# A change to a kernel

A Trainium2 kernel in Tile for eight cores. Each change is traced through the code before it is run; then its result is given, and at the end why.

## The inputs

From the reference program:

~~~python
kernel_name = 'mk_vit_tower_postln_d1_tok_img768_r4_c92eb0'
~~~

The reference program's inputs, by name, type and shape, before any split over the cores:

~~~text
x: bfloat16 [128, 3, 64, 64]
L0_tok_W: bfloat16 [768, 192]
L0_attn_w_q: bfloat16 [192, 768]
L0_attn_w_k: bfloat16 [192, 768]
L0_attn_w_v: bfloat16 [192, 768]
L0_attn_w_o: bfloat16 [768, 192]
L0_attn_b_o: bfloat16 [192]
L0_ffn_gate_w: bfloat16 [192, 16]
L0_ffn_gate_b: bfloat16 [16]
L0_ffn_fc1_w: bfloat16 [16, 192, 384]
L0_ffn_fc1_b: bfloat16 [16, 384]
L0_ffn_ln_w: bfloat16 [16, 384]
L0_ffn_ln_b: bfloat16 [16, 384]
L0_ffn_fc2_w: bfloat16 [16, 384, 192]
L0_ffn_fc2_b: bfloat16 [16, 192]
~~~

## The kernel

This version passes the check below.

~~~python
import concourse.bass as bass
import concourse.tile as tile
from concourse import mybir
from concourse.masks import make_identity
from concourse.libnrt import PhysicalAddress, get_dma_mask_from_physical, logical_to_physical_core_id
from concourse.kernels.custom_comms.operand import DstId, remote_transfer
BF = mybir.dt.bfloat16
F32 = mybir.dt.float32
ACT = mybir.ActivationFunctionType
OP = mybir.AluOpType
AX = mybir.AxisListType
EPS = 1e-5
ORDER = [0, 1] + list(range(6, 16)) + [2, 3, 4, 5]
NCOEF = 12
NE = 16
def input_shard_spec():
    return {"x": (("core_a", "core_b", "hbm"), None, None, None)}
def kernel(tc, ins, outs):
    nc = tc.nc
    ins = {k: v[tuple(slice(None) for _ in v.shape)] for k, v in ins.items()}
    x = ins["x"]
    out = outs[0][:, :, :]
    with (
        tc.sbuf_pool(name="sb", bufs=1) as sb,
        tc.psum_pool(name="ps", bufs=1) as ps,
        tc.manual_schedule(engines={mybir.EngineType.PE, mybir.EngineType.Pool, mybir.EngineType.DVE, mybir.EngineType.Activation}),
    ):
        cnt = [0]
        def S(shape, dt=BF, name=None):
            cnt[0] += 1
            n = name or f"s{cnt[0]}"
            return sb.tile(shape, dt, name=n, tag=n)
        def P(bank, shape, dt=F32):
            cnt[0] += 1
            n = f"p{cnt[0]}"
            return ps.tile(shape, dt, name=n, tag=n, offset=bank * 2048)
        x_sb = S([128, 3, 512], name="x_sb")
        W_sb = S([128, 2, 3, 192], name="W_sb")
        wq_sb = S([96, 2, 768], name="wq_sb")
        wk_sb = S([96, 2, 768], name="wk_sb")
        wv_sb = S([96, 2, 768], name="wv_sb")
        wo_sb = S([128, 6, 192], name="wo_sb")
        gw_sb = S([97, 2, NE], name="gw_sb")
        fc1_sb = S([97, 2, NE, 384], name="fc1_sb")
        fc2_sb = S([128, NE, 3, 192], name="fc2_sb")
        ln_sb = S([32, 384], name="ln_sb")
        bo_sb = S([128, 192], name="bo_sb")
        fb_sb = S([128, 192], name="fb_sb")
        cs_sb = S([128, 192], name="cs_sb")
        ident = S([128, 128], name="ident")
        xv = x.rearrange("b c (z p) w -> c b z (p w)", p=8)
        nc.sync.dma_start(out=x_sb[:, 0], in_=xv[0])
        nc.gpsimd.dma_start(out=x_sb[:, 1], in_=xv[1])
        nc.sync.dma_start(out=x_sb[:, 2], in_=xv[2])
        make_identity(nc, ident[:])
        nc.sync.dma_start(out=W_sb[:], in_=ins["L0_tok_W"].rearrange("(u q c) e -> q u c e", u=2, c=3))
        for t, n in ((wq_sb, "q"), (wk_sb, "k"), (wv_sb, "v")):
            nc.sync.dma_start(out=t[:], in_=ins["L0_attn_w_" + n].rearrange("(j p) n -> p j n", j=2))
        nc.gpsimd.dma_start(out=ln_sb[0:16], in_=ins["L0_ffn_ln_w"])
        nc.gpsimd.dma_start(out=ln_sb[16:32], in_=ins["L0_ffn_ln_b"])
        nc.vector.memset(bo_sb[:], 0.0)
        nc.vector.memset(fb_sb[:], 0.0)
        nc.gpsimd.dma_start(out=bo_sb[0:1], in_=ins["L0_attn_b_o"].unsqueeze(0))
        f2v = ins["L0_ffn_fc2_w"].rearrange("e (p k) d -> p e k d", k=3)
        f1v = ins["L0_ffn_fc1_w"].rearrange("e (j p) h -> p j e h", j=2)
        def load2(c):
            es = slice(c * 4, c * 4 + 4)
            nc.sync.dma_start(out=fc2_sb[:, es], in_=f2v[:, es])
        def load1(c):
            es = slice(c * 4, c * 4 + 4)
            for j in range(2):
                nc.sync.dma_start(out=fc1_sb[0:96, j, es], in_=f1v[:, j, es])
        load2(0)
        nc.sync.dma_start(out=wo_sb[:], in_=ins["L0_attn_w_o"].rearrange("(k p) n -> p k n", p=128))
        load2(1)
        load1(0)
        load2(2)
        load2(3)
        load1(1)
        load1(2)
        load1(3)
        warm = S([128, 512], name="warm")
        actw = S([128, 1], name="actw")
        mA = S([128, 128], name="mA")
        mB = S([128, 192], name="mB")
        nc.vector.memset(warm[:], 0.0)
        nc.scalar.activation(out=actw[:], in_=warm[:, 0:1], func=ACT.Exp)
        nc.gpsimd.dma_start(out=gw_sb[0:96], in_=ins["L0_ffn_gate_w"].rearrange("(j p) n -> p j n", j=2))
        nc.gpsimd.dma_start(out=gw_sb[96:97, 1], in_=ins["L0_ffn_gate_b"].unsqueeze(0))
        nc.gpsimd.dma_start(out=fb_sb[0:16], in_=ins["L0_ffn_fc2_b"])
        nc.gpsimd.dma_start(out=fc1_sb[96:97, 1], in_=ins["L0_ffn_fc1_b"].unsqueeze(0))
        nc.vector.memset(mA[:], 0.0)
        nc.vector.memset(mB[:], 0.0)
        mAv = mA[:].rearrange("p (a h c) -> p a h c", h=2, c=16)
        mBv = mB[:].rearrange("p (a h c) -> p a h c", h=2, c=16)
        nc.vector.memset(mAv[0:1, :, 0], 1.0)
        nc.vector.memset(mAv[32:33, :, 1], 1.0)
        nc.vector.memset(mBv[0:1, :, 1], -1e30)
        nc.vector.memset(mBv[32:33, :, 0], -1e30)
        mhalf = S([128, 2], F32, name="mhalf")
        nc.gpsimd.memset(mhalf[:], -0.5)
        onesq = S([128, 128], name="onesq")
        nc.gpsimd.memset(onesq[:], 1.0)
        lnZ = S([128, 3, 520], name="lnZ")
        nc.vector.memset(lnZ[:], 0.0)
        w2p = S([128, NE, 3, 194], name="w2p")
        nc.gpsimd.memset(w2p[:, :, :, 192:193], 1.0)
        h1T = S([97, 2, 256], name="h1T")
        nc.gpsimd.memset(h1T[96:97, :, :], 1.0)
        ge = S([128, 2, 20], F32, name="ge")
        g3 = S([128, 2, 8], F32, name="g3")
        comb = S([128, 2, NE], F32, name="comb")
        coef = S([128, 2, 128], name="coef")
        for i in range(5):
            nc.gpsimd.memset(ge[:, :, 15 + i:16 + i], -1.0 - i)
            nc.gpsimd.memset(g3[:, :, 3 + i:4 + i], -1.0 - i)
        nc.gpsimd.memset(comb[:, :, 0:1], 1.0)
        nc.gpsimd.memset(coef[:], 0.0)
        epst = S([128, 1], F32, name="epst")
        nc.gpsimd.memset(epst[:], EPS)
        every = S([128, 8, 384], name="every")
        sel = S([128, 128], name="sel")
        nc.vector.memset(sel[:], 0.0)
        nident = S([128, 128], name="nident")
        def sel_copy():
          nc.vector.tensor_scalar_mul(out=nident[:], in0=ident[:], scalar1=-1.0)
          nc.vector.tensor_copy(
            out=sel[0:16].rearrange("p (g s) -> p s g", s=32)[:, 8:12],
            in_=ident[0:16, 0:16].rearrange("p (i g) -> p i g", g=4),
        )
        def evac(i, out, in_):
            (nc.vector.tensor_copy if i % 2 == 0 else nc.scalar.copy)(out=out, in_=in_)
        def warmup(n, bank):
            pw = P(bank, [128, 512])
            for _ in range(n):
                nc.tensor.matmul(pw[:], warm[:, 0:128], warm[:], start=True, stop=True)
        warmup(5, 7)
        p_h0T = [P(6 + j, [96, 256]) for j in range(2)]
        p_sc = [P(4, [128, 2, 512]), P(6, [128, 2, 512])]
        def mask(hf):
            for i in range(2):
                nc.tensor.matmul(p_sc[hf][:, i, 0:192], mA[:], mB[:], start=True, stop=True)
        x2 = S([128, 3, 4, 128], name="x2")
        xT = S([128, 3, 2, 256], name="xT")
        def relayout(c):
            nc.vector.tensor_copy(
                out=x2[:, c].rearrange("k w (p v) -> k w p v", p=8),
                in_=x_sb[:, c, :].rearrange("k (p w v) -> k w p v", p=8, w=4),
            )
        def patch_t(c):
            for w2 in range(2):
                pt = P(2 * c + w2, [128, 2, 128], BF)
                for i in range(2):
                    nc.tensor.transpose(pt[:, i, :], x2[:, c, w2 * 2 + i], ident[:])
                evac(
                    w2,
                    xT[:, c].rearrange("q u (r w) -> q w r u", w=4)[:, w2 * 2:w2 * 2 + 2],
                    pt[:].rearrange("q w (r u) -> q w r u", u=2),
                )
        relayout(0)
        relayout(1)
        patch_t(0)
        relayout(2)
        patch_t(1)
        patch_t(2)
        sel_copy()
        nc.vector.memset(every[:, 0:4], 0.0)
        for c in range(3):
            for u in range(2):
                for j in range(2):
                    i = c * 2 + u
                    nc.tensor.matmul(
                        p_h0T[j][:], W_sb[:, u, c, j * 96:j * 96 + 96], xT[:, c, u], start=i == 0, stop=i == 5,
                        skip_group_check=True,
                    )
        h0T = S([96, 2, 256], name="h0T")
        for j in range(2):
            evac(j, h0T[:, j], p_h0T[j][:])
        nc.vector.memset(every[:, 4:8], 0.0)
        mask(0)
        p_ln = P(3, [128, 3, 32], BF)
        for k in range(3):
            nc.tensor.transpose(p_ln[:, k], ln_sb[:, k::3], ident[0:32, 0:32])
        lnT = S([128, 3, 16], F32, name="lnT")
        nc.scalar.copy(out=lnT[:], in_=p_ln[:, :, 0:16])
        lnZv = lnZ[:].rearrange("p k (i s) -> p k i s", s=130)[:, :, :, 0:128]
        lnZv = lnZv.rearrange("p k i (g q) -> p k i g q", q=32)
        for w in range(2):
            nc.scalar.copy(
                out=lnZv[:, :, :, :, w],
                in_=p_ln[:, :, w * 16:w * 16 + 16].rearrange("p k (i g) -> p k i g", g=4),
            )
        qk = S([128, 6, 2, 256], name="qk")
        def proj_qk(m, bank):
            pq = P(bank, [128, 2, 256])
            for i, w in enumerate((wq_sb, wk_sb)):
                for j in range(2):
                    nc.tensor.matmul(
                        pq[:, i], w[:, j, m * 128:m * 128 + 128], h0T[:, j], start=j == 0, stop=j == 1
                    )
            evac(0 if m in (1, 3) else 1, qk[:, m], pq[:])
        def scores(hf):
            for h in range(hf * 6, hf * 6 + 6):
                for t in range(2):
                    for g in range(4):
                        r = slice((h % 2) * 64, (h % 2) * 64 + 64)
                        cs = slice(t * 128 + g * 32, t * 128 + g * 32 + 32)
                        o = t * 96 + (h // 2 - hf * 3) * 32
                        nc.tensor.matmul(
                            p_sc[hf][g * 32:g * 32 + 32, h % 2, o:o + 32],
                            qk[r, h // 2, 0, cs], qk[r, h // 2, 1, cs],
                            start=False, stop=True, skip_group_check=True,
                        )
        mx = S([128, 2, 2, 6], name="mx")
        sm = S([128, 2, 2, 6], F32, name="sm")
        pe_ = S([128, 2, 2, 6, 32], name="pexp")
        pn = S([128, 2, 2, 6, 32], name="pnorm")
        pT = S([128, 2, 2, 6, 32], name="pT")
        def scv(hf):
            return p_sc[hf][:, :, 0:192].rearrange("p i (a k) -> p i a k", k=32)
        def sm_max(hf):
            nc.vector.tensor_reduce(out=mx[:, hf], in_=scv(hf), axis=AX.X, op=OP.max)
        def sm_sub(hf):
            for i in range(2):
                nc.tensor.matmul(
                    p_sc[hf][:, i, 0:192], nident[:], mx[:, hf, i].unsqueeze(2).to_broadcast([128, 6, 32]),
                    start=False, stop=True, skip_group_check=True,
                )
        def sm_exp(hf):
            nc.scalar.activation(out=pe_[:, hf], in_=scv(hf), func=ACT.Exp, scale=0.125)
        def sm_sum(hf):
            nc.vector.tensor_reduce(out=sm[:, hf], in_=pe_[:, hf], axis=AX.X, op=OP.add)
            nc.vector.reciprocal(out=sm[:, hf], in_=sm[:, hf])
        def sm_mul(hf, eng, ks=slice(0, 2)):
            eng.tensor_tensor(
                out=pn[:, hf, ks], in0=pe_[:, hf, ks],
                in1=sm[:, hf, ks].unsqueeze(3).to_broadcast([128, ks.stop - ks.start, 6, 32]), op=OP.mult,
            )
        def sm_t(hf):
            nc.vector.transpose(
                out=pT[:, hf].rearrange("p i a b -> p (i a b)"), in_=pn[:, hf].rearrange("p i a b -> p (i a b)")
            )
        v_sb = S([128, 2, 768], name="v_sb")
        def proj_v(t, hf, bank):
            pv = P(bank, [128, 384])
            for j in range(2):
                nc.tensor.matmul(
                    pv[:], h0T[:, j, t * 128:t * 128 + 128], wv_sb[:, j, hf * 384:hf * 384 + 384],
                    start=j == 0, stop=j == 1,
                )
            return t, hf, pv
        def keep_v(t, hf, pv):
            nc.scalar.copy(out=v_sb[:, t, hf * 384:hf * 384 + 384], in_=pv[:])
        def prep_w2(e, eng):
            if eng is nc.gpsimd:
                eng.tensor_tensor(
                    out=w2p[:, e, :, 0:192], in0=fc2_sb[:, e],
                    in1=lnT[:, :, e].unsqueeze(2).to_broadcast([128, 3, 192]), op=OP.mult,
                )
            else:
                for k in range(3):
                    eng.tensor_scalar_mul(out=w2p[:, e, k, 0:192], in0=fc2_sb[:, e, k], scalar1=lnT[:, k, e:e + 1])
        p_res = [P(2 + t, [128, 192]) for t in range(2)]
        def residual(t):
            nc.tensor.matmul(p_res[t][:], onesq[:], bo_sb[:], start=True, stop=False, skip_group_check=True)
            for i in range(6):
                c, u = divmod(i, 2)
                nc.tensor.matmul(
                    p_res[t][:], xT[:, c, u, t::2], W_sb[:, u, c, :], start=False, stop=False, skip_group_check=True
                )
        for m, bank in enumerate((0, 1, 2, 3, 0)):
            proj_qk(m, bank)
        for i, (w, bank) in enumerate(((wq_sb, 1), (wk_sb, 2))):
            pq = P(bank, [128, 256])
            for j in range(2):
                nc.tensor.matmul(pq[:], w[:, j, 640:768], h0T[:, j], start=j == 0, stop=j == 1)
            evac(1 - i, qk[:, 5, i], pq[:])
        scores(0)
        sm_max(0)
        mask(1)
        scores(1)
        sm_max(1)
        sm_sub(0)
        sm_exp(0)
        pv = [proj_v(0, 0, 0)]
        sm_sub(1)
        sm_exp(1)
        pv += [proj_v(1, 0, 1), proj_v(0, 1, 4), proj_v(1, 1, 5)]
        for p in pv:
            keep_v(*p)
        residual(0)
        residual(1)
        sm_sum(0)
        for e in (2, 3, 0):
            prep_w2(e, nc.gpsimd)
        sm_mul(0, nc.gpsimd)
        sm_sum(1)
        sm_mul(1, nc.gpsimd, slice(0, 1))
        sm_mul(1, nc.vector, slice(1, 2))
        sm_t(0)
        sm_t(1)
        nc.scalar.activation(out=actw[:], in_=epst[:], func=ACT.Sqrt)
        p_cs = P(7, [128, 192])
        def cs_rows(i):
            for k in range(3):
                for g in range(4):
                    e = 4 * i + g
                    nc.tensor.matmul(
                        p_cs[32 * g:32 * g + 32], lnZ[:, k, e * 32:e * 32 + 32], fc2_sb[:, e, k],
                        start=False, stop=i == 3 and k == 2, skip_group_check=True, tile_position=(0, 32 * g),
                    )
        mu = S([128, 4, 192], F32, name="mu")
        def centre(i):
            wc = w2p[:, ORDER[NCOEF + i], :, 0:192]
            nc.vector.scalar_tensor_tensor(
                out=wc, in0=mu[:, i].unsqueeze(1).to_broadcast([128, 3, 192]), scalar=-1.0 / 384, in1=wc,
                op0=OP.mult, op1=OP.add,
            )
        for e in (4, 5, 1, 6, 7, 8, 9, 10, 11, 12):
            prep_w2(e, nc.gpsimd)
        late = [(e, k) for e in (13, 14, 15) for k in range(3)]
        def prep_late():
            if late:
                e, k = late.pop(0)
                nc.gpsimd.tensor_tensor(
                    out=w2p[:, e, k, 0:192], in0=fc2_sb[:, e, k],
                    in1=lnT[:, k, e:e + 1].to_broadcast([128, 192]), op=OP.mult,
                )
        OT = S([128, 6, 2, 4, 32], name="OT")
        p_o = [P(b, [128, 6, 2, 32]) for b in (0, 1, 4, 5)]
        for hf in range(2):
            for h in range(hf * 6, hf * 6 + 6):
                for t in range(2):
                    for g in range(4):
                        pr = slice(g * 32, g * 32 + 32)
                        nc.tensor.matmul(
                            p_o[g][(h % 2) * 64:(h % 2) * 64 + 64, h // 2, t],
                            v_sb[pr, t, h * 64:h * 64 + 64], pT[pr, hf, h % 2, t * 3 + h // 2 - hf * 3],
                            start=True, stop=True, skip_group_check=True, tile_position=(g * 32, (h % 2) * 64),
                        )
        for g in range(4):
            evac(g, OT[:, :, :, g, :], p_o[g][:])
        nc.tensor.matmul(p_cs[:], sel[:], fb_sb[:], start=True, stop=False, skip_group_check=True)
        def sums(n, pm):
            for i in range(2):
                for k in range(3):
                    nc.tensor.matmul(
                        pm[:, i], onesq[:], w2p[:, ORDER[NCOEF + n * 2 + i], k, 0:192], start=k == 0, stop=k == 2
                    )
        def keep_sums(n, pm):
            nc.scalar.copy(out=mu[:, n * 2:n * 2 + 2], in_=pm[:])
        p_mu0 = P(6, [128, 2, 192])
        sums(0, p_mu0)
        keep_sums(0, p_mu0)
        cs_rows(0)
        for t in range(2):
            for k in range(6):
                nc.tensor.matmul(
                    p_res[t][:], OT[:, k].rearrange("p a g q -> p (a g q)")[:, t::2], wo_sb[:, k],
                    start=False, stop=k == 5, skip_group_check=True,
                )
        def norm_apply(out_, src, st):
            nc.vector.tensor_scalar(
                out=out_, in0=src, scalar1=st[0][:, 0:1], scalar2=st[1][:], op0=OP.subtract, op1=OP.mult
            )
        acc = [S([128, 192], F32, name=f"acc{t}") for t in range(2)]
        h1b = S([128, 2, 192], name="h1b")
        p_mu1 = P(4, [128, 2, 192])
        sums(1, p_mu1)
        cs_rows(1)
        st1 = [[S([128, n], F32, name=f"l1{n}_{t}") for n in (6, 2, 1)] for t in range(2)]
        def bn(t, src, st):
            nc.vector.bn_stats(out=st[0][:], in_=src)
        def rstd(st):
            nc.vector.bn_aggr(out=st[1][:], in_=st[0][:])
            nc.scalar.activation(out=st[2][:], in_=st[1][:, 1:2], func=ACT.Sqrt, bias=epst[:])
        def rec(st):
            nc.vector.reciprocal(out=st[2][:], in_=st[2][:])
        bn(0, p_res[0][:], st1[0])
        rstd(st1[0])
        bn(1, p_res[1][:], st1[1])
        rec(st1[0])
        rstd(st1[1])
        keep_sums(1, p_mu1)
        norm_apply(h1b[:, 0], p_res[0][:], st1[0][1:])
        rec(st1[1])
        norm_apply(h1b[:, 1], p_res[1][:], st1[1][1:])
        nc.scalar.activation(out=actw[:], in_=epst[:], func=ACT.Gelu)
        p_hT = [P(t, [96, 2, 128], BF) for t in range(2)]
        for t in range(2):
            for j in range(2):
                nc.tensor.transpose(p_hT[t][:, j], h1b[:, t, j * 96:j * 96 + 96], ident[:])
            nc.vector.tensor_copy(out=h1T[0:96, :, t * 128:t * 128 + 128], in_=p_hT[t][:])
            if t == 0:
                cs_rows(2)
        av = S([128, NE, 2], F32, name="av")
        combr = S([128, NE, 2], F32, name="combr")
        coefv = coef[:].rearrange("p t (g s) -> p t s g", s=32)
        def coefm(e):
            return coef[:, :, 32 * (e % 4) + 2 * (e // 4)]
        gts = {}
        hs = {}
        pgs = {}
        gbank = [0]
        def next_bank():
            gbank[0] += 1
            return (gbank[0] - 1) % 4
        def dve_sq(i):
            return i in (1, 5, 9, 14)
        def fc1(i):
            e = ORDER[i]
            ph = P(4 + (i % 2) * 2, [128, 3, 256])
            for k in range(3):
                for j in range(2):
                    K = 96 + j
                    nc.tensor.matmul(
                        ph[:, k], fc1_sb[0:K, j, e, k::3], h1T[0:K, j], start=j == 0, stop=j == 1
                    )
            hs[i] = ph
        def gelu(i):
            e = ORDER[i]
            ph = hs.pop(i)
            gt = sb.tile([128, 3, 256], BF, name="gt", tag="gt", bufs=4)
            for ks in ((slice(0, 2), slice(2, 3)) if i == 0 else (slice(0, 3),)):
                nc.scalar.activation(out=gt[:, ks], in_=ph[:, ks], func=ACT.Gelu)
            g2 = sb.tile([128, 3, 256], BF, name="g2", tag="g2", bufs=4)
            gts[e] = (gt, g2)
            if not dve_sq(i) and i < NE - 1:
                act_square(i)
        def act_square(i):
            gt, g2 = gts[ORDER[i]]
            nc.scalar.activation(out=g2[:], in_=gt[:], func=ACT.Square)
        def square(e):
            gt, g2 = gts[e]
            nc.vector.tensor_tensor(out=g2[:], in0=gt[:], in1=gt[:], op=OP.mult)
        def fc2(e):
            gt, g2 = gts[e]
            pgs[e] = P(next_bank(), [128, 2, 256])
            for t in range(2):
                for k in range(3):
                    nc.tensor.matmul(
                        pgs[e][:, t, 0:193], gt[:, k, t * 128:t * 128 + 128], w2p[:, e, k, 0:193],
                        start=k == 0, stop=k == 2, skip_group_check=True,
                    )
        def sumsq(e):
            gt, g2 = gts.pop(e)
            for t in range(2):
                for k in range(3):
                    nc.tensor.matmul(
                        pgs[e][:, t, 193:194], g2[:, k, t * 128:t * 128 + 128], onesq[:, 0:1],
                        start=k == 0, stop=k == 2, skip_group_check=True,
                    )
        sts = {}
        def stat(e, p=None):
            stat_a(e)
            if p is not None:
                scale(p)
            stat_b(e)
            if p is not None and p in ORDER[:NCOEF]:
                nc.vector.scalar_tensor_tensor(
                    out=coefm(p), in0=sts[p][0][:], scalar=-1.0 / 384, in1=av[:, p], op0=OP.mult, op1=OP.mult
                )
            stat_c(e)
        def stat_a(e):
            sts[e] = [sb.tile([128, 2], F32, name=n, tag=n, bufs=3) for n in ("sv", "rr", "w")]
            nc.vector.tensor_copy(out=sts[e][0][:], in_=pgs[e][:, :, 192])
        def stat_b(e):
            sv, rr, w = sts[e]
            nc.vector.scalar_tensor_tensor(
                out=w[:], in0=sv[:], scalar=-1.0 / 384, in1=sv[:], op0=OP.mult, op1=OP.mult
            )
        def stat_c(e):
            sv, rr, w = sts[e]
            nc.vector.scalar_tensor_tensor(
                out=w[:], in0=w[:], scalar=384 * EPS, in1=pgs[e][:, :, 193], op0=OP.add, op1=OP.add
            )
            nc.gpsimd.tensor_tensor(out=rr[:], in0=w[:], in1=mhalf[:], op=OP.pow)
            prep_late()
        def scale(p):
            nc.vector.tensor_tensor(out=av[:, p], in0=sts[p][1][:], in1=combr[:, p], op=OP.mult)
        def accum(p, ts=(0, 1)):
            for t in ts:
                nc.vector.scalar_tensor_tensor(
                    out=acc[t][:], in0=pgs[p][:, t, 0:192], scalar=av[:, p, t:t + 1], in1=acc[t][:],
                    op0=OP.mult, op1=OP.add,
                )
        p_g = P(6, [128, 2, NE])
        pgv = [p_g[:, t] for t in range(2)]
        for t in range(2):
            if t:
                cs_rows(3)
                nc.scalar.copy(out=cs_sb[:], in_=p_cs[:])
            for j in range(2):
                K = 96 + j
                nc.tensor.matmul(
                    pgv[t], h1T[0:K, j, t * 128:t * 128 + 128], gw_sb[0:K, j], start=j == 0, stop=j == 1
                )
        fc1(0)
        fc1(1)
        ngm = S([128, 2], F32, name="ngm")
        gs = S([128, 2], F32, name="gs")
        gd = S([128, 2, 15], F32, name="gd")
        gth = S([128, 2, 15], F32, name="gth")
        gdn = S([128, 2, 15], F32, name="gdn")
        g8 = S([128, 2, 8], F32, name="g8")
        gr = S([128, 2, 20], F32, name="gr")
        gsrc = p_g[:, :, 1:16]
        nc.vector.tensor_reduce(out=ngm[:], in_=gsrc, axis=AX.X, op=OP.max)
        nc.vector.tensor_tensor(
            out=gd[:], in0=gsrc, in1=ngm[:].unsqueeze(2).to_broadcast([128, 2, 15]), op=OP.subtract
        )
        nc.scalar.activation(out=gth[:], in_=gd[:], func=ACT.Tanh, scale=0.5)
        gelu(0)
        gelu(1)
        for t in range(2):
            norm_apply(acc[t][:], p_res[t][:], st1[t][1:])
        nc.vector.tensor_scalar(out=gdn[:], in0=gth[:], scalar1=-1.0, scalar2=1.0, op0=OP.mult, op1=OP.add)
        nc.vector.reciprocal(out=gdn[:], in_=gdn[:])
        nc.vector.scalar_tensor_tensor(
            out=ge[:, :, 0:15], in0=gth[:], scalar=1.0, in1=gdn[:], op0=OP.add, op1=OP.mult
        )
        nc.vector.tensor_reduce(out=gs[:], in_=ge[:, :, 0:15], axis=AX.X, op=OP.add)
        for t in range(2):
            nc.vector.max(out=g8[:, t], in_=ge[:, t, 0:15])
        nc.vector.tensor_copy(out=g3[:, :, 0:3], in_=g8[:, :, 0:3])
        for t in range(2):
            nc.vector.match_replace(out=gr[:, t], in_to_replace=g3[:, t], in_values=ge[:, t], imm_value=0.0)
        square(ORDER[1])
        nc.vector.tensor_tensor(out=gr[:], in0=ge[:], in1=gr[:], op=OP.subtract)
        nc.vector.reciprocal(out=gs[:], in_=gs[:])
        nc.vector.tensor_tensor(
            out=comb[:, :, 1:16], in0=gr[:, :, 0:15], in1=gs[:].unsqueeze(2).to_broadcast([128, 2, 15]), op=OP.mult
        )
        combT = comb[:].rearrange("p t e -> p e t")
        nc.vector.tensor_scalar_mul(out=combr[:], in0=combT, scalar1=384.0 ** 0.5)
        combv = comb[:].rearrange("p t (i g) -> p t i g", g=4)
        nc.vector.tensor_copy(out=coefv[:, :, 1:9:2], in_=combv)
        nc.vector.tensor_copy(out=coefv[:, :, 8:12], in_=combv)
        p_fT = P(4, [128, 2, 128], BF)
        cT = S([128, 2, 128], name="cT")
        p_f = P(5, [128, 2, 192])
        for i in range(NE - 2):
            e = ORDER[i]
            fc2(e)
            fc1(i + 2)
            if i + 2 == NE - 1:
                for t in range(2):
                    nc.tensor.transpose(p_fT[:, t], coef[:, t], ident[:])
            gelu(i + 2)
            sumsq(e)
            if dve_sq(i + 1) and i:
                square(ORDER[i + 1])
            if i + 2 == NE - 1:
                nc.vector.tensor_copy(out=cT[:], in_=p_fT[:])
            if i < NE - 3:
                stat(e, ORDER[i - 1] if i else None)
                if i:
                    accum(ORDER[i - 1])
            if i in (0, 5, 6, 9):
                centre((0, 5, 6, 9).index(i))
        fin = S([128, 2, 192], name="fin")
        st2 = [[S([128, n], F32, name=f"l2{n}_{t}") for n in (6, 2, 1)] for t in range(2)]
        e12, e13, e14, e15 = ORDER[12:]
        act_square(NE - 1)
        nc.scalar.activation(out=actw[:], in_=epst[:], func=ACT.Sqrt)
        fc2(e14)
        for t in range(2):
            nc.tensor.matmul(p_f[:, t], cT[:, t], cs_sb[:], start=True, stop=True)
        sumsq(e14)
        fc2(e15)
        sumsq(e15)
        def correct(t):
            nc.vector.tensor_tensor(out=acc[t][:], in0=acc[t][:], in1=p_f[:, t], op=OP.add)
        stat_a(e13)
        scale(e12)
        stat_b(e13)
        accum(e12, [0])
        stat_c(e13)
        accum(e12, [1])
        stat_a(e14)
        correct(0)
        stat_b(e14)
        correct(1)
        stat_c(e14)
        stat_a(e15)
        scale(e13)
        stat_b(e15)
        accum(e13, [0])
        stat_c(e15)
        accum(e13, [1])
        scale(e14)
        accum(e14, [0])
        scale(e15)
        accum(e15, [0])
        accum(e14, [1])
        bn(0, acc[0][:], st2[0])
        accum(e15, [1])
        rstd(st2[0])
        bn(1, acc[1][:], st2[1])
        rstd(st2[1])
        rec(st2[0])
        norm_apply(fin[:, 0], acc[0][:], st2[0][1:])
        rec(st2[1])
        norm_apply(fin[:, 1], acc[1][:], st2[1][1:])
        fflat = fin[:].rearrange("p t d -> p (t d)")
        ov = out.rearrange("(r z) n d -> r (z n d)", r=8).rearrange("r (p f) -> p r f", p=128)
        groups = [[1], [2], [4, 5], [3, 6], [7]]
        with tc.collective(replica_groups=[list(range(8))], shared_outs=[every[:]], sems=len(groups)) as cc:
            for arm in tc.SwitchCoreId([mybir.EngineType.Pool], n=512):
                rank = arm.logical % 8
                base = arm.logical - rank
                n4 = arm.node_id_4
                phys = [logical_to_physical_core_id((base + r) % 128, n4, trn_type="TRN2") for r in range(8)]
                mask = [get_dma_mask_from_physical(p, phys[0]) for p in phys]
                if rank:
                    pa = PhysicalAddress.from_phys(phys[0])
                    for t in range(2):
                        cc.remote_dma(
                            every[:, rank, t * 192:t * 192 + 192], fin[:, t],
                            remote_sem=cc.sems[[rank in g for g in groups].index(True)], pid=pa.pnc,
                            routing_id=pa.rid, dma_engine_mask=mask[rank],
                        )
                else:
                    cc.wait_entry_barrier(synchronizes=[every[:]])
                    for sem, rs in zip(cc.sems, groups):
                        n = sum(2 * bin(mask[r]).count("1") for r in rs)
                        cc.wait_inc(sem, n, acquire=[every[:, r] for r in rs])
        nc.sync.dma_start(out=ov[:, 0], in_=fflat)
        for eng, g in zip((nc.sync, nc.scalar, nc.sync, nc.scalar, nc.sync), groups):
            rs = slice(g[0], g[-1] + 1, g[-1] - g[0] or 1)
            eng.dma_start(out=ov[:, rs], in_=every[:, rs])
~~~

## The check

Each version is built for the chip and then run in the instruction-level simulator with its race detector on. The run must end, and the outputs must be finite and agree with the reference within bounds. A version can fail by a data race, a semaphore race, a deadlock, NaN or inf, wrong values, a read of memory that it has not written, or a refusal by the build. The simulator fills memory that was never written with NaN and refuses most reads of bytes that still belong to an earlier tile. Tile gives a tile its slot at its first write; tiles of one tag take their slots in the order in which the code first writes them, while other ready work may be reordered; a deadlock over slots is found when the kernel is built.

## Change 1, to the kernel above

~~~diff
--- before.py
+++ after.py
@@ -316,9 +316,9 @@
                 out=wc, in0=mu[:, i].unsqueeze(1).to_broadcast([128, 3, 192]), scalar=-1.0 / 384, in1=wc,
                 op0=OP.mult, op1=OP.add,
             )
-        for e in (4, 5, 1, 6, 7, 8, 9, 10, 11, 12):
+        for e in (4, 5, 1, 6, 7, 8, 9, 10, 11):
             prep_w2(e, nc.gpsimd)
-        late = [(e, k) for e in (13, 14, 15) for k in range(3)]
+        late = [(e, k) for e in (12, 13, 14, 15) for k in range(3)]
         def prep_late():
             if late:
                 e, k = late.pop(0)
@@ -425,7 +425,7 @@
                 nc.scalar.activation(out=gt[:, ks], in_=ph[:, ks], func=ACT.Gelu)
             g2 = sb.tile([128, 3, 256], BF, name="g2", tag="g2", bufs=4)
             gts[e] = (gt, g2)
-            if not dve_sq(i) and i < NE - 1:
+            if not dve_sq(i) and 0 < i < NE - 1:
                 act_square(i)
         def act_square(i):
             gt, g2 = gts[ORDER[i]]
@@ -512,6 +512,7 @@
         nc.scalar.activation(out=gth[:], in_=gd[:], func=ACT.Tanh, scale=0.5)
         gelu(0)
         gelu(1)
+        act_square(0)
         for t in range(2):
             norm_apply(acc[t][:], p_res[t][:], st1[t][1:])
         nc.vector.tensor_scalar(out=gdn[:], in0=gth[:], scalar1=-1.0, scalar2=1.0, op0=OP.mult, op1=OP.add)
@@ -542,21 +543,26 @@
         for i in range(NE - 2):
             e = ORDER[i]
             fc2(e)
+            if i == 1:
+                sumsq(ORDER[0])
+                stat(ORDER[0])
+                centre(0)
             fc1(i + 2)
             if i + 2 == NE - 1:
                 for t in range(2):
                     nc.tensor.transpose(p_fT[:, t], coef[:, t], ident[:])
             gelu(i + 2)
+            if i == 0:
+                continue
             sumsq(e)
-            if dve_sq(i + 1) and i:
+            if dve_sq(i + 1):
                 square(ORDER[i + 1])
             if i + 2 == NE - 1:
                 nc.vector.tensor_copy(out=cT[:], in_=p_fT[:])
             if i < NE - 3:
-                stat(e, ORDER[i - 1] if i else None)
-                if i:
-                    accum(ORDER[i - 1])
-            if i in (0, 5, 6, 9):
+                stat(e, ORDER[i - 1])
+                accum(ORDER[i - 1])
+            if i in (5, 6, 9):
                 centre((0, 5, 6, 9).index(i))
         fin = S([128, 2, 192], name="fin")
         st2 = [[S([128, n], F32, name=f"l2{n}_{t}") for n in (6, 2, 1)] for t in range(2)]
~~~

### Trace

1. The hunks, in order.
 - Hunk 1: expert 12 leaves the early Pool list of `prep_w2`, and `late` grows from 9 to 12 entries. This touches `w2p[:, 12]` and the order in which Pool writes `w2p[:, 12..15]`.
 - Hunk 2: `gelu(0)` no longer calls `act_square(0)`. This touches one `g2` slot.
 - Hunk 3: `act_square(0)` is called after `gelu(1)`.
 - Hunk 4: at i=0 the loop ends after `gelu(2)`. At i=1, after `fc2(ORDER[1])`, it runs `sumsq(ORDER[0])`, `stat(ORDER[0])` and `centre(0)`. This touches PSUM bank 0, the tags `sv`, `rr` and `w`, `mu[:, 0]` and `w2p[:, 2]`.

2. Squares of trip 0. `gelu(0)` still writes `gts[0] = (gt, g2)`, and `act_square(0)` reads `gts[ORDER[0]]` before any pop. `dve_sq(0)` is false, so nothing else writes that g2. The `gt` written in two slices by `gelu(0)` is complete before the square. Its reader, `sumsq(0)`, now comes at i=1, later than the write. `square(ORDER[1])` still runs before the loop and covers the g2 of trip 1. At i=1, `dve_sq(2)` is false, and Activation has squared trip 2 inside `gelu(2)` at i=0. Every g2 has one writer ahead of its reader.

3. Could the later pop of `gts[0]` starve the four `gt`/`g2` slots? Allocations before the loop are trips 0 and 1, and i=0 adds trip 2. At i=1 `sumsq(0)` is issued before `gelu(3)`, so the fourth slot is taken at i=1, and trip 4 at i=2 reuses the slot of trip 0, whose last readers were issued at i=1. There is no cycle.

4. PSUM. `next_bank` hands 0 to `pgs[ORDER[0]]` and 1 to `pgs[ORDER[1]]`. Bank 0 is handed out again at i=4. Its last reader for expert 0 is `accum(ORDER[0])` at i=1, inside the `accum(ORDER[i - 1])` line. The PSUM page of the Trainium skill says that `first_mm` clears the bits of the whole bank and not its data. `sumsq(0)` with `start=k == 0` clears bank 0 only after all six matmuls of `fc2(0)` have finished their groups, so columns 0..192 of each half keep their sums. `fc2(1)`, issued between, is in bank 1. This closes.

5. The stat sequence at i=1. `stat(ORDER[0])` with p=None runs stat_a, stat_b and stat_c, which fills `sts[0]`. Then `stat(ORDER[1], ORDER[0])` reads `sts[0][1]` in `scale` and `sts[0][0]` in the coefficient line. Both exist. With `bufs=3`, trips 0 and 1 take two slots and trip 2 the third. Trip 3 reuses the slot of trip 0 after its last read at i=1.

6. `centre(0)` writes `w2p[:, 2]` from `mu[:, 0]`, written by `keep_sums(0, p_mu0)` well earlier. Expert 2 is `ORDER[12]`, read by `fc2` at i=12. `sums(0, p_mu0)` read the uncentred rows long before. The move from i=0 to i=1 is harmless.

7. The late list. `prep_late` pops one entry per `stat_c`. Only `prep_late` now writes columns 0:192 of `w2p[:, 12..15]`; the memset reaches only `192:193`. `ORDER` is 0, 1, 6, 7, 8, 9, 10, 11, 12, 13, 14, 15, 2, 3, 4, 5, so experts 12, 13, 14 and 15 are consumed by `fc2` at i = 8, 9, 10 and 11. Does each get its three pops first?
 - i=0: `continue`, no pop.
 - i=1: two pops, (12,0) and (12,1).
 - i=2: (12,2).
 - i=3, 4, 5: (13,0), (13,1), (13,2).
 - i=6, 7, 8: (14,0), (14,1), (14,2).
 - i=9: (15,0). i=10: (15,1).
 - i=11: (15,2), inside `stat(e, ORDER[i - 1])`.

8. Against the readers: expert 12 is complete at i=2 and read at i=8. Expert 13 is complete at i=5 and read at i=9. Expert 14 is complete at i=8 and read at i=10. For expert 15, trip 11 starts with `fc2(e)`, whose matmuls read `w2p[:, e, k, 0:193]` for k = 0, 1, 2. At that point 11 pops have been made (two at i=1, one each at i=2..10), while 12 are needed. The twelfth, (15,2), is traced later in the same trip.

9. Was this sound before? There the list had 9 entries popped at i=0..8, so (15,2) came at i=8, three trips before `fc2(15)`. The three added entries use up those three trips, leaving the last one a trip late.

10. Could scheduling rescue it? `tc.manual_schedule` names PE and Pool among its engines. Moreover, the read precedes the write in the traced code, so the dependency recorded is write-after-read: Pool's write of (15,2) is held behind the matmul, never the reverse. This also rules out a race here, since the pair is ordered, only in the wrong direction. It forms no wait cycle either, because the matmul does not wait for Pool's late write.

11. What does the matmul see? `w2p` is its own tag with `bufs=1`, and columns 0:192 of (15,2) have had no write at all. `centre` touches only experts 2 to 5. The tile as a whole already has its slot, from the memset of column 192 and earlier experts, and the bytes lie in that slot, which no earlier tile used. They hold the NaN fill.

12. Propagation: with k=2, `fc2(15)` adds gt times NaN into `pgs[15][:, t, 0:192]`, for both t. Column 192 is good, so `sv`, `rr` and `av` remain finite. `accum(15)` at i=12 multiplies the NaN columns by `av` and adds them into `acc[t]`; a zero gate does not remove a NaN. Every token row becomes NaN, and the second layer norm carries that to `fin` and the output.

13. Remaining place: the new late product for expert 12 has the operand form of the other late entries, with SBUF inputs and output on Pool, and `fc2_sb` and `lnT` are written before the loop. It is legal.

14. Weighing. The squares, slots, banks and stats close. The one fault is certain on every schedule: `fc2(15)` reads its third slice of `w2p` before the twelfth `prep_late`. Because the bytes lie inside a tile that already owns its slot, the likely sign is the NaN fill passing through PSUM and `acc`, rather than a refused read. The forecast is NaN, with a report of an unwritten read as the alternative.

Verdict before the run: it produces NaN or inf (chance of passing: 3 in 100).

### Result

The version read memory that it had not written, or went out of bounds.

~~~text
concourse.bass_interp.WorkerFailure: Worker process crashed during simulation: 1 (exit code 1), 2 (exit code 1), 3 (exit code 1), 4 (exit code 1), 5 (exit code 1), 6 (exit code 1), 7 (exit code 1), 8 (exit code 1)
Worker 1 raised RuntimeError: Attempt to read data for sbuf tensor w2p_167 (id: 27) accessed memory that's partially uninitialized
(The other workers' errors are in this exception's `raised`, and on stderr.)
~~~

## Trying a fix

Step 8 found it. `w2p_167` is `w2p`; "partially uninitialized" fits `w2p[:, 15, 2, 0:193]`, where only column 192 is written, and all eight workers run that same trip 11. The `continue` leaves trip 0 without a pop, so a `prep_late()` there supplies the missing twelfth.

~~~diff
--- before.py
+++ after.py
@@ -554,4 +554,5 @@
             gelu(i + 2)
             if i == 0:
+                prep_late()
                 continue
             sumsq(e)
~~~

The pops before `fc2(15)` become one at i=0, two at i=1 and nine over i=2..10: twelve, so (15,2) is written at i=10. Experts 12, 13 and 14 finish at i=1, 4 and 7, before their reads at i=8, 9 and 10. The new call reads only `fc2_sb` and `lnT`, takes no slot, and its slice has no earlier reader. What remains is a fault hidden by the stopped run; the delayed squares, slots and banks recount cleanly. Chance of passing: 94 in 100.

The patched version passed the check.

The run confirms that twelve pops before `fc2(15)` suffice (simulator only; the patched version was not run on a chip). The patch cures the fault: (15,2) is now written at i=10. It gives up a small part of the change, since Pool again has a late product in trip 0, though the postponed statistics and squares stay postponed. One extra `prep_late()` placed anywhere else between the loop's start and the end of i=10, in place of this one, would also give twelve pops before `fc2(15)`.

## Why change 1 failed

For a matmul like `fc2(15)`, the slice it reads must be written, in traced order, before its read; here that follows from the code and the message. Before the change, nine entries met one pop a trip from i=0, so the last write came at i=8, three trips ahead of its reader at i=11. A chip would be harmed too (not run), since the matmul would use stale SBUF bytes.

The trace in hindsight. The verdict named the wrong outcome: it forecast NaN or inf, with a report of an unwritten read only as the alternative in step 14, and the run stopped at such a report. The cause was right. Steps 7 and 8 decided it, and their counts stand.

Step 14 is false where it says "the likely sign is the NaN fill passing through PSUM and `acc`, rather than a refused read". The simulator refused the read of the partly unwritten slice, so the propagation in step 12 was never reached. Step 11 is right that the bytes lie in the slot of `w2p`, but holding the slot did not let the read through.

The patched version passed with one more pop in trip 0, which bears out the count; no second fault showed.

To carry over. When a change adds entries to a list that is drained inside a loop, or moves a drain, count the drains traced before each consumer. A read traced ahead of its only write is an unwritten read even inside a tile that is already partly written.
